# A change to a kernel

A Trainium2 kernel in raw Bass. Each change is traced through the code before it is run; then its result is given, and at the end why.

## The inputs

From the reference program:

~~~python
kernel_name = 'mk_adj_preln_d2_adj_r2_b6f35d'
~~~

The reference program's inputs, by name, type and shape:

~~~text
x: float32 [16, 512, 384]
adj: bool [16, 512, 512]
L0_gnn_W: float32 [12, 384, 32]
L0_gnn_b: float32 [32]
L0_gnn_w_src: float32 [12, 32, 1]
L0_gnn_w_dst: float32 [12, 32, 1]
L0_gnn_H_w: float32 [384, 384]
L0_gnn_H_b: float32 [384]
L1_gnn_Wq: float32 [384, 384]
L1_gnn_bq: float32 [384]
L1_gnn_Wk: float32 [384, 384]
L1_gnn_bk: float32 [384]
L1_gnn_Wv: float32 [384, 384]
L1_gnn_bv: float32 [384]
L1_gnn_Wf: float32 [384, 384]
L1_gnn_bf: float32 [384]
~~~

## The kernel

This version passes the check below. Parts that the changes do not touch are left out, as marked.

~~~python
from contextlib import ExitStack
import concourse.bass as bass
from concourse import mybir
F32, F32R, BF16, U8 = mybir.dt.float32, mybir.dt.float32r, mybir.dt.bfloat16, mybir.dt.uint8
ALU = mybir.AluOpType
ACT = mybir.ActivationFunctionType
AX_X = mybir.AxisListType.X
P = 128
NBATCH, N, D = 16, 512, 384
NT = N // P
KT = D // P
GH, GE = 12, 32
PAIRS = GH // 2
G_RING = 4
AH, AE = 6, 64
APAIRS = AH // 2
# ... lines 17 to 19 left out
class Batch:
# ... lines 21 to 24 left out
    def index(self):
        return self.j * 2 + self.c
# ... lines 27 to 30 left out
        self.sem, self.per_batch = sem, per_batch
        self.credit = 2 * per_batch
    def done(self, batch, n):
        return batch.j * (2 * self.per_batch) + ((batch.c + 2) * self.per_batch + n)
# ... lines 35 to 40 left out
    def done(self, batch):
        return batch.half() * (16 * self.count) + 32 * self.count
# ... lines 43 to 63 left out
def graph_phase(nc, x, adj, w, w_src, w_dst, h_w, h_b, parts, g_rows):
    with ExitStack() as ctx:
        def sb(name, shape, dt=F32):
# ... lines 67 to 106 left out
        prob = sb("prob", [P, 8, N])
        flat_prob = prob[:, :, :].rearrange("p a n -> p (a n)")
# ... lines 109 to 113 left out
        ps_t = ctx.enter_context(nc.psum_tensor("g_ps_t", [P, NT, P], F32))
# ... lines 115 to 167 left out
        front_uses = (
# ... lines 169 to 172 left out
            + [(("rows", 0), (clip_done, 1), (qbrow_done, 2))]
# ... lines 174 to 179 left out
        def bank(name, i=0):
# ... lines 181 to 191 left out
        def _(sp):
# ... lines 193 to 201 left out
            for r in range(4):
                for src, at in ((w_src, 0), (w_dst, 32), (w_dst, 64)):
                    cols = flat[GE * r:GE * (r + 1), r + at:r + at + 2 * (P + 4) + 1:P + 4]
                    sp.dma_start(cols, src.rearrange("(q r) e o -> r e (q o)", r=4)[r, :, :],
# ... lines 206 to 208 left out
            def load(batch):
# ... lines 210 to 212 left out
                sp.dma_start(adj8[p][:, :, :], adj[batch.index, :, :].rearrange("(t p) m -> p t m", p=P)
# ... lines 214 to 216 left out
                sp.dma_start(xin[p][:, :, :], x[batch.index, :, :].rearrange("(t p) d -> p t d", p=P)
                             ).then_inc(x_in.sem(batch), 16)
            def store_h0(batch):
                sp.wait_ge(h0_done.sem, h0_done.done(batch, NT))
                sp.sem_inc(alone_sp, 1)
                sp.dma_start(parts["h0"][batch.index, :, :, :], h0[batch.parity][:, :, :]
                             ).then_inc(h0_out.sem(batch), 16)
            def store_gate(batch):
                sp.wait_ge(gate_done.sem, gate_done.done(batch, NT))
                sp.sem_inc(alone_sp, 1)
                sp.dma_start(parts["gate"][batch.index, :, :, :], gate[:, :, :]).then_inc(gate_out.sem, 16)
                sp.wait_ge(hm_done.sem, hm_done.done(batch, 1))
                sp.sem_inc(alone_sp, 1)
                sp.dma_start(parts["hmean"][batch.index, :, :], hmean[0:1, :]).then_inc(hmean_out.sem, 16)
            def store_raw(batch):
                sp.wait_ge(final_done.sem, final_done.done(batch, 2))
                sp.sem_inc(alone_sp, 1)
                sp.dma_start(parts["raw"][batch.index, :, :, :], raw[batch.parity][:, :, :]
# ... lines 235 to 248 left out
            def slot(att, front, tail, ahead):
# ... lines 250 to 252 left out
                if front is not None:
                    store_h0(front)
                if tail is not None:
                    store_raw(tail)
# ... lines 257 to 263 left out
                if front is not None:
                    store_g(front)
                    for pr in range(G_AHEAD):
                        spread_g(front, pr)
# ... lines 268 to 276 left out
        def _(pool):
# ... lines 278 to 286 left out
            def front_norm(f):
                pool.wait_ge(var_eps.sem, var_eps.done(f, 1))
                pool.wait_ge(h0_done.sem, h0_done.done(f, 0))
                pool.wait_ge(shift_done.sem, shift_done.done(f, 0))
                pool.tensor_tensor(rstd[:, :], mv[:, :, 1], minus_half[:, :], ALU.pow
                                   ).then_inc(rstd_done.sem, 1)
            def slot(att, f, tail):
                if f is not None:
                    front_norm(f)
            run_slots(pool, slot)
        @block.scalar
        def _(act):
# ... lines 299 to 306 left out
            def front_cast(f):
# ... lines 308 to 311 left out
                for t in range(NT):
                    act.activation(adjb[:, t], adj8[p][:, t], ACT.Copy, accum_out=deg[:, t:t + 1]
                                   ).then_inc(adj_cast.sem, 1)
            def front_norm(f):
                act.wait_ge(shift_done.sem, shift_done.done(f, 1))
                act.wait_ge(hT_ready.sem, hT_ready.done(f, -KT))
                act.wait_ge(h0_out.sem(f), h0_out.before(f))
                for t in range(NT):
                    act.activation(h0[f.parity][:, t], xin[f.parity][:, t], ACT.Relu, bias=shift[:, t:t + 1],
                                   scale=rstd[:, t:t + 1]).then_inc(h0_done.sem, 1)
# ... lines 322 to 335 left out
            def front_h(f, *tiles):
                act.wait_ge(thT_ready.sem, thT_ready.done(f, 0))
                act.wait_ge(h2_done.sem, h2_done.done(f, 0))
                for t in tiles:
                    act.wait_ge(h_ready.sem, h_ready.done(f, t + 1))
                    act.activation(th[:, t], bank("h", t)[:, 0:D], ACT.Tanh).then_inc(th_done.sem, 1)
                    act.activation(hs[:, t], bank("h", t)[:, 0:D], ACT.Copy).then_inc(hs_done.sem, 1)
            def front_thT(f):
                act.wait_ge(rows_ready.sem, rows_ready.done(f, 0))
                for k in range(KT):
                    act.wait_ge(thT_ready.sem, thT_ready.done(f, k + 1))
                    act.activation(thT[:, k], bank("thT", k)[:, :], ACT.Copy).then_inc(thT_done.sem, 1)
# ... lines 348 to 353 left out
            def mean(f):
                act.wait_ge(hmean_out.sem, hmean_out.done(f, 0))
                act.wait_ge(hm_ready.sem, hm_ready.done(f, 1))
                act.activation(hmean[:, :], bank("hm")[:, 0:D], ACT.Copy).then_inc(hm_done.sem, 1)
            def front_adjT(f):
                act.wait_ge(prob_done.sem, prob_done.done(f, -GH * NT))
                for t in range(NT):
                    act.wait_ge(adjT_ready.sem, adjT_ready.done(f, t + 1))
                    act.activation(adjT[f.parity][:, t], bank("adjT", t)[:, 0:N // 2].bitcast(BF16), ACT.Copy
                                   ).then_inc(adjT_done.sem, 1)
            def front_rows(f):
                rows = bank("rows")
# ... lines 366 to 372 left out
                act.activation(qb_rows[32:32 + GH, :], rows[32:32 + GH, :], ACT.Exp,
                               bias=ext[32:32 + GH, 2:3], scale=SLOPE - 1.0).then_inc(qbrow_done.sem, 1)
                act.activation(qb_rows[64:64 + GH, :], rows[64:64 + GH, :], ACT.Exp,
                               bias=ext[64:64 + GH, 3:4]).then_inc(qbrow_done.sem, 1)
            def front_qb(f):
# ... lines 378 to 380 left out
                turned = bank("qbT")[:, :].rearrange("p (t c) -> p t c", t=NT)
                act.activation(qb[f.parity][:, :, :], turned[:, :, 32:76], ACT.Copy).then_inc(qb_done.sem, 1)
            def turned(b, pr):
                act.wait_ge(out_ready.sem, out_ready.done(b, pr + 1))
                act.wait_ge(raw_out.sem(b), raw_out.before(b))
                act.activation(raw[b.parity][:, :, 64 * pr:64 * (pr + 1)].rearrange("p t (a e) -> p t a e", a=2),
                               ps_t[:, :, :].rearrange("p t (a c) -> p t a c", a=2)[:, :, :, 0:GE],
                               ACT.Copy).then_inc(raw_done.sem, 1)
                act.activation(raw[b.parity][:, :, D + 2 * pr:D + 2 * (pr + 1)], ps_t[:, :, GE:GE + 65:64],
                               ACT.Copy).then_inc(raw_done.sem, 1)
            front_before = [[(front_norm,)], [], [(front_h, 3), (front_colsum,)], [], [(front_rows,)], []]
            front_after = [[(front_transposed,)], [(front_h, 0, 1), (front_cast,), (front_h, 2)],
                           [(front_thT,), (front_adjT,)], [], [(front_qb,)], []]
            def slot(att, f, tail):
                for pr in range(PAIRS):
                    if tail is not None and pr == 0:
                        turned(tail, PAIRS - 1)
# ... lines 398 to 400 left out
                    if f is not None:
                        for step, *args in front_before[pr]:
                            step(f, *args)
                    if att is not None and pr > 0:
                        turned(att, pr - 1)
                    if att is not None:
                        act.wait_ge(prob_used.sem, prob_used.done(att, 8 * (pr + 1)))
                        act.wait_ge(out_ready.sem, out_ready.done(att, pr - 1))
                        act.activation(oT[pr % 2][:, :], ps_o[pr % 2][:, :], ACT.Copy
                                       ).then_inc(oT_done.sem, 1)
                    if f is not None:
                        for step, *args in front_after[pr]:
                            step(f, *args)
            run_slots(act, slot)
        @block.tensor
        def _(pe):
# ... lines 417 to 423 left out
            def split_product(out, pairs, bias=None):
# ... lines 425 to 429 left out
                for n, (lhs, rhs) in enumerate(terms):
                    mm = pe.matmul(out, lhs, rhs, start=n == 0, stop=n == len(terms) - 1)
                return mm
            def front_transpose(f):
                for k in range(KT):
                    wait_bank(pe, f, "hT", k)
                    for t in range(NT):
                        pe.wait_ge(h0_done.sem, h0_done.done(f, t + 1))
                        mm = pe.transpose(bank("hT", k)[:, t * P:(t + 1) * P],
                                          h0[f.parity][:, t, k * P:(k + 1) * P], ident[:, :])
                    mm.then_inc(hT_ready.sem, 1)
            def front_adjT(f):
                for m in range(NT):
# ... lines 443 to 445 left out
                    for t in range(NT):
                        mm = pe.transpose(out[:, t * P:(t + 1) * P], adjb[:, t, m * P:(m + 1) * P],
                                          identb[:, :])
                    mm.then_inc(adjT_ready.sem, 1)
            def front_linear(f, name, tiles, r_hi, r_lo, ready):
                pe.wait_ge(hi_done.sem, hi_done.done(f, KT))
                pe.wait_ge(lo_done.sem, lo_done.done(f, KT))
                for t in tiles:
                    wait_bank(pe, f, name, t)
                    cols = slice(t * P, (t + 1) * P)
                    split_product(bank(name, t)[:, 0:D],
                                  [(hT_hi[:, k, cols], hT_lo[:, k, cols], r_hi[:, k], r_lo[:, k])
# ... lines 458 to 470 left out
            def front_thT(f):
                for k in range(KT):
                    wait_bank(pe, f, "thT", k)
                    for t in range(NT):
                        pe.wait_ge(th_done.sem, th_done.done(f, t + 1))
                        mm = pe.transpose(bank("thT", k)[:, t * P:(t + 1) * P], th[:, t, k * P:(k + 1) * P],
                                          ident[:, :])
                    mm.then_inc(thT_ready.sem, 1)
            def front_rows(f):
                wait_bank(pe, f, "rows")
                pe.wait_ge(thT_done.sem, thT_done.done(f, KT))
                for k in range(KT):
                    mm = pe.matmul(bank("rows")[:, :], wsd[:, k], thT[:, k], start=k == 0, stop=k == KT - 1)
                mm.then_inc(rows_ready.sem, 1)
            def front_qbT(f):
                wait_bank(pe, f, "qbT")
                pe.wait_ge(qbrow_done.sem, qbrow_done.done(f, 2))
                for t in range(NT):
                    mm = pe.transpose(bank("qbT")[:, t * P:(t + 1) * P], qb_rows[:, t * P:(t + 1) * P],
                                      ident[:, :])
                mm.then_inc(qbT_ready.sem, 1)
            front_before = [[(front_transpose,)], [(front_h, 0, 1)], [(front_thT,)], [(front_rows,)],
                            [(front_qbT,)], []]
            front_after = [[], [(front_h, 2, 3)], [(front_adjT,)], [], [], []]
            def turn(b, pr):
                pe.wait_ge(oT_done.sem, oT_done.done(b, pr + 1))
                pe.wait_ge(raw_done.sem, raw_done.done(b, 2 * pr))
                for t in range(NT):
                    mm = pe.transpose(ps_t[:, t], oT[pr % 2][:, t * P:(t + 1) * P], ident[:, :])
                mm.then_inc(out_ready.sem, 1)
            def slot(att, f, tail):
# ... lines 502 to 504 left out
                for pr in range(PAIRS):
                    if att is not None:
# ... lines 507 to 509 left out
                        for m in range(NT):
                            for a in range(2):
# ... lines 512 to 514 left out
                                pe.matmul(ps_o[pr % 2][64 * a:64 * a + GE + 1, :],
                                          h2[att.parity][:, m, h], prob[:, n % 8],
                                          start=m == 0, stop=m == NT - 1).then_inc(prob_used.sem, 1)
                    if f is not None:
                        for step, *args in front_before[pr]:
                            step(f, *args)
                    if att is not None:
                        turn(att, pr)
                    if f is not None:
                        for step, *args in front_after[pr]:
                            step(f, *args)
            run_slots(pe, slot)
        @block.vector
        def _(dve):
# ... lines 529 to 545 left out
            def front_norm(f):
                p = f.parity
                dve.wait_ge(x_in.sem(f), x_in.done(f))
                for t in range(NT):
                    dve.bn_stats(stats[:, t], xin[p][:, t]).then_inc(stat_done.sem, 1)
                dve.wait_ge(rstd_done.sem, rstd_done.done(f, 0))
                dve.wait_ge(shift_done.sem, shift_done.done(f, 0))
                for t in range(NT):
                    dve.wait_ge(stat_done.sem, stat_done.done(f, t + 1))
                    dve.sem_inc(alone_dve, 1)
                    dve.bn_aggr(mv[:, t], stats[:, t]).then_inc(mv_done.sem, 1)
                dve.wait_ge(mv_done.sem, mv_done.done(f, NT))
                dve.tensor_scalar(mv[:, :, 1], mv[:, :, 1], EPS, None, ALU.add).then_inc(var_eps.sem, 1)
            def front_shift(f):
                dve.wait_ge(rstd_done.sem, rstd_done.done(f, 1))
                dve.wait_ge(h0_done.sem, h0_done.done(f, 0))
                dve.scalar_tensor_tensor(out=shift[:, :], in0=mv[:, :, 0], scalar=-1.0, in1=rstd[:, :],
                                         op0=ALU.mult, op1=ALU.mult).then_inc(shift_done.sem, 1)
# ... lines 564 to 579 left out
            def front_rows(f):
                rows = bank("rows")
# ... lines 582 to 584 left out
                dve.tensor_reduce(ext[0:96, 0:1], rows[0:96, :], AX_X, ALU.max).then_inc(ext_done.sem, 1)
                dve.tensor_reduce(ext[0:96, 1:2], rows[0:96, :], AX_X, ALU.min).then_inc(ext_done.sem, 1)
# ... lines 587 to 598 left out
                dve.tensor_scalar(s_clip[0:GH, :], rows[0:GH, :], ext[0:GH, 4:5], ext[0:GH, 5:6],
# ... lines 600 to 610 left out
            def probabilities(b, pr, part):
# ... lines 612 to 617 left out
                for m in range(2 * part, 2 * part + 2):
                    for a in range(2):
# ... lines 620 to 622 left out
                        dve.scalar_tensor_tensor(out=prob[:, n % 8], in0=g_all[:, g_slot(b, pr) + a],
# ... lines 624 to 636 left out
            front = [[[front_norm], [], [front_shift], []], [[], [], [front_transposed], []], [[], [], [], []],
                     [[], [], [], [front_colsum]], [[], [], [front_rows], []], [[], [], [], [front_h2]]]
            def slot(att, f, tail):
                for pr in range(PAIRS):
                    for part in range(4):
                        if f is not None:
                            for step in front[pr][part]:
                                step(f)
                        if part < 2 and att is not None:
                            probabilities(att, pr, part)
                        if part == 2 and pr == 0 and tail is not None:
                            finish(tail)
            run_slots(dve, slot)
def dense_phase(nc, x, parts, b_g, x1, rdn_rows, adj, w_q, b_q, w_k, b_k, w_v, b_v, w_f, b_f, out):
    with ExitStack() as ctx:
        def sb(name, shape, dt=F32):
# ... lines 653 to 678 left out
        s_hi = [sb(f"s_hi{i}", [P, APAIRS, N], F32R) for i in range(2)]
        s_lo = [sb(f"s_lo{i}", [P, APAIRS, N], F32R) for i in range(2)]
        v = [sb(f"v{i}", [P, NT, D]) for i in range(2)]
        prob = sb("prob", [P, 16, N])
        probT = sb("probT", [P, 4, N])
        neg_max = sb("neg_max", [P, AH, NT])
        den = sb("den", [P, AH, NT])
        rdn = sb("rdn", [P, 32])
        rdnT = sb("rdnT", [P, 32])
        rdn_all = [sb(f"rdn_all{i}", [P, N]) for i in range(2)]
        context = sb("context", [P, N])
        c_hi = [sb(f"c_hi{i}", [P, APAIRS, N], F32R) for i in range(2)]
        c_lo = [sb(f"c_lo{i}", [P, APAIRS, N], F32R) for i in range(2)]
        res = sb("res", [P, NT, D])
        flat_prob = prob[:, :, :].rearrange("p a n -> p (a n)")
        stage = [flat_prob[:, i * KT * D:(i + 1) * KT * D].rearrange("p (k n) -> p k n", k=KT)
# ... lines 695 to 702 stand in the diff
        weights_in, consts_in = [sem(f"weights_in{i}") for i in range(4)], sem("consts_in")
        const_made, const_hi, const_lo = sem("const_made"), sem("const_hi"), sem("const_lo")
        alone_sp, alone_dve, alone_pool = sem("alone_sp"), sem("alone_dve"), sem("alone_pool")
        raw_in = Steps(sem("raw_in"), 16)
        gate_in = Steps(sem("gate_in"), 16)
        h0_in = Steps(sem("h0_in"), 16)
        x_in = Steps(sem("x_in"), 16)
        hmean_in = Steps(sem("hmean_in"), 16)
        x1_out = Steps(sem("x1_out"), 16)
# ... lines 712 to 732 left out
        qk_ready = steps("qk_ready", 2 * APAIRS)
        qk_hi = steps("qk_hi", 2 * APAIRS)
        qk_lo = steps("qk_lo", 2 * APAIRS)
# ... lines 736 to 738 left out
        max_done = steps("max_done", AH * NT)
        exp_done = steps("exp_done", AH * NT)
        probT_ready = steps("probT_ready", AH * NT)
        probT_act = steps("probT_act", APAIRS * NT)
        probT_dve = steps("probT_dve", APAIRS * NT)
        av_done = steps("av_done", APAIRS * 2 * NT)
        rdn_done = steps("rdn_done", APAIRS)
        turned_done = steps("turned_done", APAIRS)
        alone_act = sem("alone_act")
        rdn_out = Steps(sem("rdn_out"), 64 * APAIRS)
        rdn_in = [Steps(sem(f"rdn_in{g}"), 16) for g in range(APAIRS)]
        ctx_done = steps("ctx_done", APAIRS)
        chi_done = steps("chi_done", APAIRS)
        clo_done = steps("clo_done", APAIRS)
        f_ready = steps("f_ready", NT)
        res_done = steps("res_done", NT)
        front_uses = (
            [(("hT", k), (hi_done, k + 1), (lo_done, k + 1)) for k in range(KT)]
            + [(("qk", n), (qk_hi, n + 1), (qk_lo, n + 1)) for n in range(2 * (APAIRS - 1))]
            + [(("v", t), (v_done, t + 1)) for t in range(NT)]
            + [(("qk", n), (qk_hi, n + 1), (qk_lo, n + 1)) for n in range(2 * (APAIRS - 1), 2 * APAIRS)]
# ... lines 760 to 766 left out
            for done, count in front_uses[last][1:]:
                pe.wait_ge(done.sem, done.done(batch, count if n >= 2 else count - done.per_batch))
        E = APAIRS * NT
        V_AT = (0, 1, 2, 3)
        LAST_QK_AT = (4, 5)
        TRANSPOSE_AT = {6: (0, 1), 7: (2,)}
        QK_AT = (8, 9, 10, 11)
        PROJECT_AT = (6, 7, 8, 10)
# ... lines 775 to 781 stand in the diff
                return None
            g = (e - lag) // NT - 1
            batch, g = (att, g) if g >= 0 else (tail, g + APAIRS)
            return None if batch is None else (batch, g)
        def entry_at(att, tail, e, lag):
# ... lines 787 to 792 stand in the diff
            return 8 * ((b.parity + g) % 2) + 2 * t + a
        def wait_probT_used(eng, b, n, a):
            eng.wait_ge(av_done.sem, av_done.done(b, 2 * (n - 2) + a + 1))
        @block.sync
        def _(sp):
            for s in (raw_in, gate_in, h0_in, x_in, hmean_in, x1_out, adj_in, res_in, out_stored,
                      rdn_out, *rdn_in):
                sp.sem_inc(s.sem, s.credit)
# ... lines 801 to 810 left out
            def load_parts(b):
                sp.wait_ge(x1_done.sem, x1_done.done(b, 0))
                sp.sem_inc(alone_sp, 1)
                sp.dma_start(raw[:, :, :], parts["raw"][b.index, :, :, :]).then_inc(raw_in.sem, 16)
                sp.dma_start(hmean[:, :], parts["hmean"][b.index, :, :].broadcast_to([P, D])).then_inc(hmean_in.sem, 16)
                sp.dma_start(gate[:, :, :], parts["gate"][b.index, :, :, :]).then_inc(gate_in.sem, 16)
                sp.dma_start(h0[:, :, :], parts["h0"][b.index, :, :, :]).then_inc(h0_in.sem, 16)
            def load_x(b):
                sp.wait_ge(elu_done.sem, elu_done.done(b, 2 * NT))
                sp.sem_inc(alone_sp, 1)
                sp.dma_start(guest[:, :, :], x[b.index, :, :].rearrange("(t p) d -> p t d", p=P)
                             ).then_inc(x_in.sem, 16)
            def store_x1(b):
                sp.wait_ge(x1_done.sem, x1_done.done(b, 3 * NT))
                sp.sem_inc(alone_sp, 1)
                sp.dma_start(x1[b.index, :, :].rearrange("(t p) d -> p t d", p=P), h1[:, :, :]
                             ).then_inc(x1_out.sem, 16)
            def load(f):
                sp.wait_ge(mask_done.sem, mask_done.done(f, 0))
                sp.sem_inc(alone_sp, 1)
                sp.dma_start(adj8[:, :, :], adj[f.index, :, :].rearrange("(t p) m -> p t m", p=P)
                             ).then_inc(adj_in.sem, 16)
            def load_residual(b):
# ... lines 834 to 837 left out
                sp.dma_start(res[:, :, :], x1[b.index, :, :].rearrange("(t p) d -> p t d", p=P)
                             ).then_inc(res_in.sem, 16)
            def store(b):
                sp.wait_ge(res_done.sem, res_done.done(b, NT))
                sp.sem_inc(alone_sp, 1)
                sp.dma_start(out[b.index, :, :].rearrange("(t p) d -> p t d", p=P), res[:, :, :]
                             ).then_inc(out_stored.sem, 16)
            def slot(att, f, tail, pre):
                if pre is not None:
                    load_parts(pre)
                if f is not None:
                    load(f)
                if tail is not None:
                    load_residual(tail)
                if pre is not None:
                    load_x(pre)
                    store_x1(pre)
                if tail is not None:
                    store(tail)
# ... lines 857 to 859 left out
        def _(pool):
# ... lines 861 to 898 left out
            def slot(att, f, tail, pre):
# ... lines 900 to 905 left out
                if pre is not None:
                    gather(pre)
                if tail is not None:
                    pool.wait_ge(res_in.sem, res_in.done(tail, 16))
                    pool.tensor_tensor(res[:, :, :], res[:, :, :], bf_all[:, :].unsqueeze(1).broadcast_to([P, NT, D]),
                                       ALU.add).then_inc(res_biased.sem, 1)
                if f is not None:
                    pool.wait_ge(adj_in.sem, adj_in.done(f, 16))
                    pool.wait_ge(max_done.sem, max_done.done(f, -AH * NT))
# ... lines 915 to 917 left out
                if pre is not None:
                    blend(pre)
            run_slots_ahead(pool, slot)
        @block.scalar
        def _(act):
            for s in (h1_done, hi_done, qk_hi, v_done, exp_done, probT_act, chi_done,
# ... lines 924 to 930 left out
            def front_norm(f):
                act.wait_ge(shift_done.sem, shift_done.done(f, 1))
                act.wait_ge(x1_out.sem, x1_out.done(f, 16))
                for t in range(NT):
                    act.activation(h1[:, t], h1[:, t], ACT.Relu, bias=shift[:, t:t + 1],
                                   scale=rstd[:, t:t + 1]).then_inc(h1_done.sem, 1)
# ... lines 937 to 941 left out
            def front_qk(f, n):
                g, i = n // 2, n % 2
                act.wait_ge(score_ready.sem, score_ready.done(f, 8 * (g + 1) - 2 * E))
                act.wait_ge(qk_ready.sem, qk_ready.done(f, n + 1))
                act.wait_ge(qk_lo.sem, qk_lo.done(f, n + 1 - 2 * APAIRS))
                act.activation(s_hi[i][:, g], bank("qk", n)[:, :], ACT.Identity,
                               bias=b_cols[:, i, g:g + 1]).then_inc(qk_hi.sem, 1)
            def values(f, t):
                act.wait_ge(av_done.sem, av_done.done(f, -2 * E))
                act.wait_ge(v_ready.sem, v_ready.done(f, t + 1))
                act.activation(v[f.parity][:, t], bank("v", t)[:, 0:D], ACT.Copy).then_inc(v_done.sem, 1)
            def store_rdn(b, g):
# ... lines 954 to 958 left out
            def spread_rdn(b, g):
# ... lines 960 to 966 left out
            def context_hi(b, g):
                act.wait_ge(ctx_done.sem, ctx_done.done(b, g + 1))
                act.wait_ge(f_ready.sem, f_ready.done(b, -NT))
                act.activation(c_hi[b.parity][:, g], context[:, :], ACT.Identity, bias=b_cols[:, 2, g:g + 1]
                               ).then_inc(chi_done.sem, 1)
            def exponentials(b, e, a):
                g, t = e // NT, e % NT
                h = 2 * g + a
                tile = prob[:, prob_slot(b, g, t, a)]
                act.wait_ge(max_done.sem, max_done.done(b, 2 * e + a + 1))
                act.wait_ge(rdn_done.sem, rdn_done.done(b, g - APAIRS + 1))
                act.activation(tile, tile, ACT.Exp, bias=neg_max[:, h, t:t + 1],
                               scale=-1.0, accum_out=den[:, h, t:t + 1]).then_inc(exp_done.sem, 1)
# ... lines 980 to 986 stand in the diff
                act.wait_ge(x1_done.sem, x1_done.done(b, 0))
                act.activation(guest[:, t], hmean[:, :], ACT.Copy, scale=raw[:, t, D + GH:D + GH + 1]
                               ).then_inc(share_done.sem, 1)
            def exponential(b, t):
# ... lines 991 to 1026 stand in the diff
            for s in (hT_ready, qk_ready, v_ready, score_ready, probT_ready, av_done, f_ready):
                pe.sem_inc(s.sem, s.credit)
            pe.wait_ge(const_made, 3)
            pe.wait_ge(const_hi, 4)
            pe.wait_ge(const_lo, 5)
            def split_product(out, pairs):
                terms = []
                for a_hi, a_lo, b_hi, b_lo in pairs:
                    terms += [(a_hi, b_hi), (a_hi, b_lo), (a_lo, b_hi)]
                for n, (lhs, rhs) in enumerate(terms):
                    mm = pe.matmul(out, lhs, rhs, start=n == 0, stop=n == len(terms) - 1)
                return mm
            def front_transpose(f, k):
                wait_bank(pe, f, "hT", k)
                for t in range(NT):
                    pe.wait_ge(h1_done.sem, h1_done.done(f, t + 1))
                    mm = pe.transpose(bank("hT", k)[:, t * P:(t + 1) * P],
                                      h1[:, t, k * P:(k + 1) * P], ident[:, :])
                mm.then_inc(hT_ready.sem, 1)
            def front_qk(f, n):
                if n == 0:
                    pe.wait_ge(hi_done.sem, hi_done.done(f, KT))
                    pe.wait_ge(lo_done.sem, lo_done.done(f, KT))
                wait_bank(pe, f, "qk", n)
                g, i = n // 2, n % 2
                cols = slice(g * P, (g + 1) * P)
                split_product(bank("qk", n)[:, :],
                              [(w_hi[i][:, k, cols], w_lo[i][:, k, cols], hT_hi[:, k], hT_lo[:, k])
                               for k in range(KT)]).then_inc(qk_ready.sem, 1)
            def values(f, t):
                wait_bank(pe, f, "v", t)
                cols = slice(t * P, (t + 1) * P)
                split_product(bank("v", t)[:, 0:D],
                              [(hT_hi[:, k, cols], hT_lo[:, k, cols], w_hi[2][:, k], w_lo[2][:, k])
                               for k in range(KT)]).then_inc(v_ready.sem, 1)
            def scores(b, e):
                g, t = e // NT, e % NT
# ... lines 1064 to 1085 stand in the diff
                g, m = n // NT, n % NT
                if m == 0:
                    pe.wait_ge(ctx_done.sem, ctx_done.done(b, g))
                    pe.wait_ge(v_done.sem, v_done.done(b, NT))
                for a, evacuated in enumerate((probT_act, probT_dve)):
                    h = 2 * g + a
                    pe.wait_ge(evacuated.sem, evacuated.done(b, n + 1))
                    pe.matmul(ps_o[64 * a:64 * a + AE, :], v[b.parity][:, m, AE * h:AE * (h + 1)],
                              probT[:, 2 * (n % 2) + a], start=m == 0, stop=m == NT - 1
                              ).then_inc(av_done.sem, 1)
            def project(b, t):
                pe.wait_ge(chi_done.sem, chi_done.done(b, APAIRS))
                pe.wait_ge(clo_done.sem, clo_done.done(b, APAIRS))
                pe.wait_ge(res_done.sem, res_done.done(b, t))
                cols = slice(t * P, (t + 1) * P)
                c = b.parity
# ... lines 1102 to 1126 stand in the diff
            for s in (stat_done, mv_done, var_eps, shift_done, lo_done, qk_lo, max_done, probT_dve,
                      rdn_done, turned_done, ctx_done, clo_done, res_done, elu_done):
                dve.sem_inc(s.sem, s.credit)
            dve.memset(rdn[:, :], 0.0).then_inc(const_lo, 1)
            for i in range(4):
                dve.wait_ge(const_hi, i + 1)
                dve.tensor_tensor(w_lo[i][:, :, :], stage[i], w_hi[i][:, :, :], ALU.subtract
                                  ).then_inc(const_lo, 1)
            dve.wait_ge(const_lo, 5)
            def front_stats(f):
                dve.wait_ge(x1_done.sem, x1_done.done(f, 3 * NT))
                for t in range(NT):
                    dve.bn_stats(stats[:, t], h1[:, t]).then_inc(stat_done.sem, 1)
            def front_norm(f):
                dve.wait_ge(rstd_done.sem, rstd_done.done(f, 0))
                dve.wait_ge(shift_done.sem, shift_done.done(f, 0))
                for t in range(NT):
                    dve.wait_ge(stat_done.sem, stat_done.done(f, t + 1))
                    dve.sem_inc(alone_dve, 1)
                    dve.bn_aggr(mv[:, t], stats[:, t]).then_inc(mv_done.sem, 1)
                dve.wait_ge(mv_done.sem, mv_done.done(f, NT))
                dve.tensor_scalar(mv[:, :, 1], mv[:, :, 1], EPS, None, ALU.add).then_inc(var_eps.sem, 1)
            def front_shift(f):
                dve.wait_ge(rstd_done.sem, rstd_done.done(f, 1))
                dve.wait_ge(h1_done.sem, h1_done.done(f, 0))
                dve.scalar_tensor_tensor(out=shift[:, :], in0=mv[:, :, 0], scalar=-1.0, in1=rstd[:, :],
                                         op0=ALU.mult, op1=ALU.mult).then_inc(shift_done.sem, 1)
# ... lines 1154 to 1158 left out
            def front_qk(f, n):
                g, i = n // 2, n % 2
                dve.wait_ge(score_ready.sem, score_ready.done(f, 8 * (g + 1) - 2 * E))
                dve.wait_ge(qk_hi.sem, qk_hi.done(f, n + 1))
                dve.scalar_tensor_tensor(out=s_lo[i][:, g], in0=bank("qk", n)[:, :],
                                         scalar=b_cols[:, i, g:g + 1], in1=s_hi[i][:, g],
                                         op0=ALU.add, op1=ALU.subtract).then_inc(qk_lo.sem, 1)
            def row_max(b, e, a):
                g, t = e // NT, e % NT
                h = 2 * g + a
                dve.wait_ge(score_ready.sem, score_ready.done(b, 2 * e + a + 1))
                if e == 0:
# ... lines 1171 to 1184 stand in the diff
                dve.reciprocal(rdn[:, 0:2 * NT].rearrange("p (a t) -> p a t", a=2), den[:, 2 * g:2 * g + 2]
                               ).then_inc(rdn_done.sem, 1)
                dve.wait_ge(rdn_done.sem, rdn_done.done(b, g + 1))
                dve.wait_ge(rdn_out.sem, rdn_out.done(b, 64 * g))
                dve.transpose(rdnT[:, :], rdn[:, :]).then_inc(turned_done.sem, 1)
            def scale_context(b, g):
                dve.wait_ge(rdn_in[g].sem, rdn_in[g].done(b, 16))
                dve.wait_ge(chi_done.sem, chi_done.done(b, g))
                dve.wait_ge(clo_done.sem, clo_done.done(b, g))
                dve.wait_ge(av_done.sem, av_done.done(b, 8 * (g + 1)))
                dve.tensor_tensor(context[:, :], ps_o[:, :], rdn_all[g % 2][:, :], ALU.mult).then_inc(ctx_done.sem, 1)
            def context_lo(b, g):
                dve.wait_ge(chi_done.sem, chi_done.done(b, g + 1))
                dve.wait_ge(ctx_done.sem, ctx_done.done(b, g + 1))
                dve.wait_ge(f_ready.sem, f_ready.done(b, -NT))
                dve.scalar_tensor_tensor(out=c_lo[b.parity][:, g], in0=context[:, :], scalar=b_cols[:, 2, g:g + 1],
                                         in1=c_hi[b.parity][:, g], op0=ALU.add, op1=ALU.subtract
                                         ).then_inc(clo_done.sem, 1)
            def residual(b, t):
                dve.wait_ge(f_ready.sem, f_ready.done(b, t + 1))
                dve.wait_ge(res_biased.sem, res_biased.done(b, 1))
                dve.tensor_tensor(res[:, t], ps_m[:, 0:D], res[:, t], ALU.add).then_inc(res_done.sem, 1)
            def elu(b, t):
                dve.wait_ge(ex_done.sem, ex_done.done(b, t + 1))
                dve.scalar_tensor_tensor(out=feat[:, t], in0=guest[:, t], scalar=1.0, in1=feat[:, t],
                                         op0=ALU.min, op1=ALU.max).then_inc(elu_done.sem, 1)
                dve.wait_ge(elu_done.sem, elu_done.done(b, 2 * t + 1))
                dve.wait_ge(h0_in.sem, h0_in.done(b, 16))
# ... lines 1213 to 1236 stand in the diff
                            front_qk(f, QK_AT.index(e))
# ... lines 1238 to 1245 stand in the diff
    def scratch(name, shape):
        return nc.dram_tensor(name, shape, F32, kind="Internal").ap()
    parts = {
        "h0": scratch("h0_scratch", [NBATCH, P, NT, D]),
        "gate": scratch("gate_scratch", [NBATCH, P, NT, D]),
        "hmean": scratch("hmean_scratch", [NBATCH, 1, D]),
        "raw": scratch("raw_scratch", [NBATCH, P, NT, RAW]),
    }
    x1 = scratch("x1_scratch", [NBATCH, N, D])
    rdn_rows = scratch("rdn_rows_scratch", [APAIRS, 2 * NT, P])
# ... lines 1256 to 1280 left out
~~~

## The check

Each version is built for the chip and then run in the instruction-level simulator with its race detector on. The run must end, and the outputs must be finite and agree with the reference within bounds. A version can fail by a data race, a semaphore race, a deadlock, NaN or inf, wrong values, a read of memory that it has not written, or a refusal by the build. The simulator fills memory that was never written with NaN and refuses most reads of bytes that still belong to an earlier tile.

## Change 1, to the kernel above

~~~diff
--- before.py
+++ after.py
@@ -695,8 +695,7 @@
                  for i in range(4)]
         def psum(name, dims=(512,)):
             return ctx.enter_context(nc.psum_tensor("a_" + name, [P, *dims], F32))
-        ps_s = [psum(f"ps_s{i}") for i in range(2)]
-        ps_p = [psum(f"ps_p{i}") for i in range(2)]
+        ps_e = [psum(f"ps_e{i}") for i in range(4)]
         ps_o = psum("ps_o")
         ps_m = psum("ps_m")
         ps_f = [psum(f"ps_f{i}") for i in range(2)]
@@ -775,7 +774,7 @@
         NORM_AT = 2
         SHARE_AT = {1: (0, 1), 2: (2, 3)}
         EXP_AT = (2, 3, 4, 5)
-        ELU_AT = (3, 4, 5, 6)
+        ELU_AT = (4, 5, 6, 7)
         block = ctx.enter_context(nc.Block())
         def pair_at(att, tail, e, lag):
             if (e - lag) % NT:
@@ -787,6 +786,8 @@
             n = e - lag
             batch, n = (att, n) if n >= 0 else (tail, n + E)
             return None if batch is None else (batch, n)
+        def entry_bank(n, a):
+            return ps_e[2 * (n % 2) + a]
         def projected_at(e):
             return [t for t in range(NT) if PROJECT_AT[t] == e]
         def prob_slot(b, g, t, a):
@@ -980,7 +981,7 @@
             def evacuate(b, n):
                 act.wait_ge(probT_ready.sem, probT_ready.done(b, 2 * n + 1))
                 wait_probT_used(act, b, n, 0)
-                act.activation(probT[:, 2 * (n % 2)], ps_p[0][:, :], ACT.Copy).then_inc(probT_act.sem, 1)
+                act.activation(probT[:, 2 * (n % 2)], entry_bank(n, 0)[:, :], ACT.Copy).then_inc(probT_act.sem, 1)
             def lone_share(b, t):
                 act.wait_ge(raw_in.sem, raw_in.done(b, 16))
                 act.wait_ge(hmean_in.sem, hmean_in.done(b, 16))
@@ -991,36 +992,42 @@
                 act.wait_ge(feat_done.sem, feat_done.done(b, 3 * t + 3))
                 act.activation(guest[:, t], feat[:, t], ACT.Exp, bias=-1.0).then_inc(ex_done.sem, 1)
             def slot(att, f, tail, pre):
-                for e in range(E):
-                    turned = entry_at(att, tail, e, NT)
-                    if turned is not None:
-                        evacuate(*turned)
-                    pair = pair_at(att, tail, e, 5)
-                    if pair is not None:
-                        context_hi(*pair)
-                    if att is not None:
-                        exponentials(att, e, 0)
-                        exponentials(att, e, 1)
-                    for step, lag in ((store_rdn, 1), (spread_rdn, 2)):
-                        pair = pair_at(att, tail, e, lag)
-                        if pair is not None:
-                            step(*pair)
+                def front(e):
                     if att is not None and e in V_AT:
                         values(att, V_AT.index(e))
                     if att is not None and e in LAST_QK_AT:
                         front_qk(att, 2 * (APAIRS - 1) + LAST_QK_AT.index(e))
-                    if pre is not None and e in SHARE_AT:
-                        for t in SHARE_AT[e]:
-                            lone_share(pre, t)
-                    if pre is not None and e in EXP_AT:
-                        exponential(pre, EXP_AT.index(e))
                     if f is not None:
-                        if e == NORM_AT:
-                            front_norm(f)
                         for k in TRANSPOSE_AT.get(e, ()):
                             front_transposed(f, k)
                         if e in QK_AT:
                             front_qk(f, QK_AT.index(e))
+                for step in range(0, E, 2):
+                    entries = (step, step + 1)
+                    if att is not None:
+                        exponentials(att, step, 0)
+                        exponentials(att, step, 1)
+                    front(step)
+                    if att is not None:
+                        exponentials(att, step + 1, 0)
+                        exponentials(att, step + 1, 1)
+                    for e in entries:
+                        turned = entry_at(att, tail, e, NT)
+                        if turned is not None:
+                            evacuate(*turned)
+                    front(step + 1)
+                    for e in entries:
+                        for action, lag in ((store_rdn, 1), (spread_rdn, 2), (context_hi, 5)):
+                            pair = pair_at(att, tail, e, lag)
+                            if pair is not None:
+                                action(*pair)
+                        if pre is not None and e in SHARE_AT:
+                            for t in SHARE_AT[e]:
+                                lone_share(pre, t)
+                        if pre is not None and e in EXP_AT:
+                            exponential(pre, EXP_AT.index(e))
+                        if f is not None and e == NORM_AT:
+                            front_norm(f)
             run_slots_ahead(act, slot)
         @block.tensor
         def _(pe):
@@ -1064,22 +1071,26 @@
                 if t == 0:
                     pe.wait_ge(qk_hi.sem, qk_hi.done(b, 2 * g + 2))
                     pe.wait_ge(qk_lo.sem, qk_lo.done(b, 2 * g + 2))
-                pe.wait_ge(max_done.sem, max_done.done(b, 2 * e))
+                pe.wait_ge(probT_act.sem, probT_act.done(b, e - 5))
+                pe.wait_ge(probT_dve.sem, probT_dve.done(b, e - 5))
                 cols = slice(t * P, (t + 1) * P)
                 for i, (q, k) in enumerate(((s_hi[0], s_hi[1]), (s_hi[0], s_lo[1]), (s_lo[0], s_hi[1]))):
                     for a in range(2):
                         rows = slice(64 * a, 64 * a + AE)
-                        mm = pe.matmul(ps_s[a][:, :], q[rows, g, cols], k[rows, g, :], start=i == 0, stop=i == 2)
+                        mm = pe.matmul(entry_bank(e, a)[:, :], q[rows, g, cols], k[rows, g, :], start=i == 0, stop=i == 2)
                         if i == 2:
                             mm.then_inc(score_ready.sem, 1)
-            def turn_prob(b, n):
+            def turn_prob(b, n, att, e):
                 g, m = n // NT, n % NT
                 if m == 0:
                     pe.wait_ge(exp_done.sem, exp_done.done(b, 8 * (g + 1)))
                 for a, evacuated in enumerate((probT_act, probT_dve)):
-                    pe.wait_ge(evacuated.sem, evacuated.done(b, n))
+                    if att is not None:
+                        pe.wait_ge(max_done.sem, max_done.done(att, 2 * e + a + 1))
+                    else:
+                        pe.wait_ge(evacuated.sem, evacuated.done(b, n - 1))
                     for t in range(NT):
-                        mm = pe.transpose(ps_p[a][:, t * P:(t + 1) * P],
+                        mm = pe.transpose(entry_bank(n, a)[:, t * P:(t + 1) * P],
                                           prob[:, prob_slot(b, g, t, a), m * P:(m + 1) * P], ident[:, :])
                     mm.then_inc(probT_ready.sem, 1)
             def attend(b, n):
@@ -1102,25 +1113,32 @@
                 split_product(ps_m[:, 0:D], [(c_hi[c][:, k, cols], c_lo[c][:, k, cols], w_hi[3][:, k], w_lo[3][:, k])
                                              for k in range(KT)]).then_inc(f_ready.sem, 1)
             def slot(att, f, tail, pre):
-                for e in range(E):
+                for step in range(0, E, 2):
+                    entries = (step, step + 1)
                     if att is not None:
-                        scores(att, e)
-                    for step, lag in ((turn_prob, NT), (attend, NT + 1)):
-                        entry = entry_at(att, tail, e, lag)
+                        for e in entries:
+                            scores(att, e)
+                    for e in entries:
+                        if att is not None and e in V_AT:
+                            values(att, V_AT.index(e))
+                        if att is not None and e in LAST_QK_AT:
+                            front_qk(att, 2 * (APAIRS - 1) + LAST_QK_AT.index(e))
+                        if f is not None:
+                            for k in TRANSPOSE_AT.get(e, ()):
+                                front_transpose(f, k)
+                            if e in QK_AT:
+                                front_qk(f, QK_AT.index(e))
+                        if tail is not None:
+                            for t in projected_at(e):
+                                project(tail, t)
+                    for e in entries:
+                        entry = entry_at(att, tail, e, NT)
                         if entry is not None:
-                            step(*entry)
-                    if att is not None and e in V_AT:
-                        values(att, V_AT.index(e))
-                    if att is not None and e in LAST_QK_AT:
-                        front_qk(att, 2 * (APAIRS - 1) + LAST_QK_AT.index(e))
-                    if f is not None:
-                        for k in TRANSPOSE_AT.get(e, ()):
-                            front_transpose(f, k)
-                        if e in QK_AT:
-                            front_qk(f, QK_AT.index(e))
-                    if tail is not None:
-                        for t in projected_at(e):
-                            project(tail, t)
+                            turn_prob(*entry, att, e)
+                    for e in entries:
+                        entry = entry_at(att, tail, e, NT)
+                        if entry is not None:
+                            attend(*entry)
             run_slots_ahead(pe, slot)
         @block.vector
         def _(dve):
@@ -1171,14 +1189,14 @@
                     dve.wait_ge(mask_done.sem, mask_done.done(b, 1))
                 dve.wait_ge(probT_ready.sem, probT_ready.done(b, 8 * (g - 1)))
                 dve.sem_inc(alone_dve, 1)
-                dve.tensor_tensor_reduce(out=prob[:, prob_slot(b, g, t, a)], in0=ps_s[a][:, :],
+                dve.tensor_tensor_reduce(out=prob[:, prob_slot(b, g, t, a)], in0=entry_bank(e, a)[:, :],
                                          in1=mask[b.parity][:, t],
                                          scale=-1.0 / AE ** 0.5, scalar=3.0e38, op0=ALU.add, op1=ALU.min,
                                          accum_out=neg_max[:, h, t:t + 1]).then_inc(max_done.sem, 1)
             def evacuate(b, n):
                 dve.wait_ge(probT_ready.sem, probT_ready.done(b, 2 * n + 2))
                 wait_probT_used(dve, b, n, 1)
-                dve.tensor_copy(probT[:, 2 * (n % 2) + 1], ps_p[1][:, :]).then_inc(probT_dve.sem, 1)
+                dve.tensor_copy(probT[:, 2 * (n % 2) + 1], entry_bank(n, 1)[:, :]).then_inc(probT_dve.sem, 1)
             def invert(b, g):
                 dve.wait_ge(exp_done.sem, exp_done.done(b, 8 * (g + 1)))
                 dve.wait_ge(turned_done.sem, turned_done.done(b, g))
@@ -1213,24 +1231,10 @@
                 dve.scalar_tensor_tensor(out=feat[:, t], in0=feat[:, t], scalar=-1.0, in1=h0[:, t],
                                          op0=ALU.add, op1=ALU.subtract).then_inc(elu_done.sem, 1)
             def slot(att, f, tail, pre):
-                for e in range(E):
-                    if att is not None:
-                        row_max(att, e, 0)
-                        row_max(att, e, 1)
-                    turned = entry_at(att, tail, e, NT)
-                    if turned is not None:
-                        evacuate(*turned)
-                    for step, lag in ((invert, 0), (scale_context, 4), (context_lo, 5)):
-                        pair = pair_at(att, tail, e, lag)
-                        if pair is not None:
-                            step(*pair)
+                def front(e):
                     if att is not None and e in LAST_QK_AT:
                         front_qk(att, 2 * (APAIRS - 1) + LAST_QK_AT.index(e))
                     if f is not None:
-                        if e < 2:
-                            (front_stats, front_shift)[e](f)
-                        if e == 0:
-                            front_norm(f)
                         for k in TRANSPOSE_AT.get(e, ()):
                             front_transposed(f, k)
                         if e in QK_AT:
@@ -1238,8 +1242,35 @@
                     if tail is not None:
                         for t in projected_at(e):
                             residual(tail, t)
-                    if pre is not None and e in ELU_AT:
-                        elu(pre, ELU_AT.index(e))
+                for step in range(0, E, 2):
+                    entries = (step, step + 1)
+                    if att is not None:
+                        for e in entries:
+                            row_max(att, e, 0)
+                            row_max(att, e, 1)
+                    for action, lag in ((invert, 0), (scale_context, 4)):
+                        pair = pair_at(att, tail, step, lag)
+                        if pair is not None:
+                            action(*pair)
+                    if f is not None and step == NORM_AT:
+                        front_shift(f)
+                    front(step)
+                    for e in entries:
+                        turned = entry_at(att, tail, e, NT)
+                        if turned is not None:
+                            evacuate(*turned)
+                    front(step + 1)
+                    pair = pair_at(att, tail, step + 1, 5)
+                    if pair is not None:
+                        context_lo(*pair)
+                    if f is not None:
+                        if step == 0:
+                            front_stats(f)
+                            front_norm(f)
+                    if pre is not None:
+                        for e in entries:
+                            if e in ELU_AT:
+                                elu(pre, ELU_AT.index(e))
             run_slots_ahead(dve, slot)
 def build(nc, x, adj, g_w, g_b, g_w_src, g_w_dst, g_h_w, g_h_b,
           w_q, b_q, w_k, b_k, w_v, b_v, w_f, b_f, out):
~~~

### Trace

1. The diff, in order.
 - PSUM: `ps_s` and `ps_p` (2 banks each) become `ps_e` (4 banks).
 - `ELU_AT` moves one entry later. `entry_bank(n, a)` is `ps_e[2 * (n % 2) + a]`.
 - ACT: `evacuate` reads `entry_bank(n, 0)`. The slot loop goes in steps of two entries.
 - PE: `scores` loses its wait on `max_done` and waits on `probT_act` and `probT_dve` at `e - 5`; it writes `entry_bank(e, a)`. `turn_prob` waits on `max_done(att, 2e+a+1)` if `att` exists, else on evacuation `n - 1`. `attend` moves from lag `NT + 1` to lag `NT`.
 - DVE: `row_max` and `evacuate` read `entry_bank`. The slot loop is paired, and `front_shift` moves to step 2.

2. Space. Before: 2+2+1+1+2 = 8 banks. After: 4+1+1+2 = 8 banks. The Trainium skill's PSUM page gives 8 banks of 2 KiB per partition, and each tile is 512 fp32, one bank. It fits.

3. Bank life in a middle slot, with `att` and `tail` present. E = 12.
 - Entry e writes scores to the banks of parity e, and `row_max` reads them.
 - `turn_prob` of n = e-4 then overwrites the same banks, since n and e have equal parity. It first waits `max_done.done(att, 2 * e + a + 1)`, so the read is over.
 - Evacuation of n brings the counts to n+1 = e-3.
 - Entry e+2 waits `done(b, (e+2) - 5)` = e-3. This matches.
 - Across the slot edge, e = 0 waits -5, the previous batch's count 7 (n = 6, turned at its entry 10). e = 1 waits -4, count 8 (n = 7). e = 2 waits -3, count 9 (tail n = 8, turned at e = 0).
 In such a slot, evacuation stands in for the removed wait because it follows a turn that followed the max.

4. A slot with only a tail. `turn_prob` waits `evacuated.done(b, n - 1)`. The previous turn of that parity is n-2, whose count is n-1. For n = 8 that is 7, for n = 11 it is 10. The earlier maxima are implied by earlier turns. Closed.

5. Can the paired order deadlock?
 - At step 0 PE issues scores 0 and 1, values 0 and 1, turns 8 and 9, attends 8 and 9. The turns need maxima 1 to 4, which DVE issues first.
 - Turn 8 needs all tail exponentials, which ended last slot.
 - Attend 8 needs `ctx_done.done(b, 2)`. DVE's `scale_context` at step 0, lag 4, gives tail g = 1 and runs before DVE's evacuations.
 - That needs av count 16, from attends 0 to 7 of last slot, and `rdn_in`, which `spread_rdn` requested at entry 10.
 - At step 4, turn n = 0 needs `exp_done` 8, from exponentials of entries 0 to 3; ACT issued them by step 2.
 - ACT's evacuations follow both exponentials of the step, and PE has issued both scores by then.
 - Projects 6 and 7 share a step: project 7 needs `res_done` 1, and DVE's `front(6)` precedes its evacuations.
 No cycle shows.

6. `prob` reuse. `row_max` waits `probT_ready.done(b, 8 * (g - 1))`. At e = 8 that is 8, from turns 0 to 3 at entries 4 to 7. At e = 4 it is 0, the previous batch complete, from turns 8 to 11 at entries 0 to 3. Both are issued earlier by PE, and the two halves alternate. Closed. `probT` reuse keeps `wait_probT_used`, with `2 * (n - 2) + a + 1`.

7. The first attending slot. Is the substitution in step 3 still good when there is no tail?
 - `entry_at` returns None when its batch is None, and the PE and DVE slots test `tail is not None`. `run_slots_ahead` itself is left out; batch 0 has no predecessor, so its attending slot has `tail` None.
 - There, for e = 0 to 3, n = e-4 is negative, so neither `turn_prob` nor `evacuate` runs.
 - Scores of e = 0 write `ps_e[0]` and `ps_e[1]`; scores of e = 2 write them again. Between them only `row_max(att, 0, a)` on DVE reads the banks.
 - The guards on scores(2) are `probT_act.done(b, -3)` and `probT_dve.done(b, -3)`. For j = 0, c = 0 the value is 2·12 - 3 = 21. The semaphores begin with the credit 24, by the `sem_inc(s.sem, s.credit)` lines whose printed lists include `probT_act` and `probT_dve`. Both waits are met from the start.
 - The wait that ordered this was `pe.wait_ge(max_done.sem, max_done.done(b, 2 * e))`: 4 maxima before e = 2. It is removed.

8. Does another PE wait between scores(0) and scores(2) bring in `max_done`?
 - PE issues scores 0, scores 1, `values(att, 0)`, `values(att, 1)`, then scores 2. Turns and attends are skipped.
 - `values` calls `wait_bank`, and the visible rule is the use two places earlier. In `front_uses`, v0 follows qk2 and qk3, so it waits on qk2's `qk_hi`/`qk_lo`, and v1 on qk3's. Those came in the preceding slot's entries 10 and 11.
 - Only v2 and v3 wait on `v_done`, which ACT raises after `exponentials(0, ...)` and so after maxima. They come after scores 2 and 3.
 - scores(2) has t = 2, so it skips the `qk_hi`/`qk_lo` waits. `TRANSPOSE_AT` and `QK_AT` start at entries 6 and 8; `project` needs a tail.
 Nothing on PE orders scores(2) after row_max(0).

9. How the overlap looks. DVE's `row_max(att, 0, 0)` also waits for the mask and `probT_ready`, so PE may run well ahead. Even if timing let the maximum finish first, no semaphore path joins that read to the later write. The same holds for entries 3, 4 and 5 against 1, 2 and 3. Values 2 and 3, through `v_done` 1 and 2, cover only the maxima of entries 0 and 1. From e = 6 the guard asks for 25, a real evacuation. The Trainium skill's PSUM page states that a TensorE write and a VectorE read of one bank and quadrant at once collide, and that the hardware does not arbitrate.

10. Remaining places. `score_ready` still increments on the last of three products. `front_shift` waits `rstd_done`, raised on another queue after `front_norm` of step 0. `elu` at entries 4 to 7 keeps its `ex_done` wait. No new fault appears.

11. Weighing. Steady slots are ordered and no deadlock is visible. In batch 0's attending slot, matmuls of entries 2 to 5 overwrite score banks that DVE has not been ordered to have read, because credit satisfies the replaced waits. This is met early and does not depend on unusual timing for the detector, so a PSUM data race is forecast. Wrong values would be a later symptom. The doubt lies in the unseen `run_slots_ahead`.

Verdict before the run: it fails with a data race (chance of passing: 7 in 100).

### Result

The version failed with a data race.

~~~text
PsumBankConflict: PSUM bank conflict (core 0): PE WRITE(a_ps_e0) and the earlier DVE READ(a_ps_e0) both use PSUM bank 0, partitions 0-31, and nothing orders them: the earlier instruction is DVE instruction #1263 and engine PE is only synchronized with DVE instructions through #1262.
Prior Instruction I-23616 : DVE TENSOR_TENSOR_REDUCE_ADD_MIN out=[dt.float32@a_prob_set:[[8192, 128], [1, 512]], dt.float32@a_neg_max_set:[[24, 128], [1, 1]]] in=[dt.float32@a_ps_e0_set:[[512, 128], [1, 512]], dt.bfloat16@a_mask0_set:[[2048, 128], [1, 512]], 300000000000000000000000000000000000000, -0.125] isa_opcode=174 verify=True op_name=TENSOR_TENSOR_REDUCE_ADD_MIN rd1_en=True subdim=0 shape=CustomDveShape.TTSS imm2=0.0 row=1 perf_max=0 stateful=False 
Current Instruction I-16179 :  PE Matmult wait:S[a_probT_dve]>=21 out=[dt.float32@a_ps_e0_set:[[512, 128], [1, 512]]] in=[dt.float32r@a_s_hi1_set:[[1536, 64], [1, 512]], dt.float32r@a_s_hi0_set+256:[[1536, 64], [1, 128]]] start_tensor_calc=True stop_tensor_calc=False tile_size=(64, 128) tile_position=(0, 0) 
~~~

## Trying a fix

Step 7 found it: `S[a_probT_dve]>=21` is its credit-satisfied guard, and `a_s_hi0_set+256` marks t = 2, hence `scores` entry 2. DVE #1263 is the unordered `row_max` of `a_ps_e0`; PE knows only #1262. The missing guard is `max_done` through entry e - 2.

~~~diff
--- before.py
+++ after.py
@@ -1072,4 +1072,5 @@
                     pe.wait_ge(qk_hi.sem, qk_hi.done(b, 2 * g + 2))
                     pe.wait_ge(qk_lo.sem, qk_lo.done(b, 2 * g + 2))
+                pe.wait_ge(max_done.sem, max_done.done(b, 2 * (e - 1)))
                 pe.wait_ge(probT_act.sem, probT_act.done(b, e - 5))
                 pe.wait_ge(probT_dve.sem, probT_dve.done(b, e - 5))
~~~

Count 2 * (e - 1) covers both maxima of entry e - 2, the last score reads of this parity, also for entries 3 to 5 without a tail. At entries 0 and 1 it reaches the previous batch's entries 10 and 11. DVE issues those maxima before anything needing the new scores, so no cycle arises, and space is unchanged. The main risk is a second fault in the reordered queues, resting on left-out waits. Chance of passing: 85 in 100.

The patched version passed the check.

The pass confirms the added `max_done` wait cures the fault for entries 2 to 5 without a tail; the patched version was not run on a chip. With a tail, and from entry 6, the evacuation waits already imply it, so little order is added. Given up is only PE's freedom to overwrite unread scores; the pairing and four shared banks stay. No other printed place shows the slip.

## Why change 1 failed

The deciding rule is from the code: credit is not an event. A wait that the starting credit satisfies orders no read or write made after that credit was given. Before the change, `pe.wait_ge(max_done.sem, max_done.done(b, 2 * e))` held PE back until DVE had read the scores. A chip is exposed too: by the Trainium skill's PSUM page the hardware does not arbitrate such a collision, and scores could be overwritten unread. How often they overlap was not run.

The trace in hindsight. The forecast was right. Step 7 decided it: the value 21 against credit 24 is the number in the message. Step 8 holds as well: no other PE wait before scores(2) orders it after row_max(0). Step 9's extension to entries 3, 4 and 5 recounts to 22, 23 and 24, all met by credit; the message names only entry 2. Step 8 rested partly on left-out lines of `wait_bank`, and steps 7 and 11 on the unseen `run_slots_ahead`; for the reported pair the message settles the doubt. The pass of the patched version supports steps 2 to 6 and step 10 for the conditions that the check runs.

To carry over. When a wait on a buffer's reader is replaced by a wait on a later user of that buffer, evaluate the new threshold for the first batch against the semaphore's starting credit, and check that the later user runs at all in the slot without a tail.
